# A change to a kernel

A Trainium2 kernel in raw Bass. Each change is traced through the code before it is run; then its result is given, and at the end why.

## The inputs

From the reference program:

~~~python
kernel_name = 'mk_xattn_ffn_d4_seqx_r8_c1eb67'
~~~

The reference program's inputs, by name, type and shape:

~~~text
x: float32 [4, 256, 256]
ctx_2048: float32 [4, 1601, 256]
pos_BxS2: int32 [4, 1601]
itok_BxS_4096_4607: int32 [4, 256]
L0_xattn_W_qkv: float32 [768, 256]
L0_xattn_W_o: float32 [256, 256]
L0_xattn_beta_q: float32 []
L0_xattn_beta_k: float32 []
L0_xattn_gate: float32 []
L0_xattn_log_tau: float32 []
L0_ffn_W1: float32 [8, 256, 512]
L0_ffn_b1: float32 [8, 512]
L0_ffn_W2: float32 [8, 512, 512]
L0_ffn_b2: float32 [8, 512]
L0_ffn_W3: float32 [8, 512, 256]
L0_ffn_b3: float32 [8, 256]
L0_ffn_Wg: float32 [256, 8]
L0_ffn_bg: float32 [8]
L1_xattn_Wq: float32 [2048, 256]
L1_xattn_Wk: float32 [512, 256]
L1_xattn_Wv: float32 [512, 256]
L1_xattn_Wo: float32 [256, 2048]
L1_xattn_q_norm_w: float32 [128]
L1_xattn_k_norm_w: float32 [128]
L1_ffn_weight: float32 [256, 256]
L1_ffn_scale_weight: float32 [256]
L1_ffn_bias: float32 [256]
L2_xattn_q_w: float32 [256, 256]
L2_xattn_q_b: float32 [256]
L2_xattn_k_w: float32 [256, 256]
L2_xattn_k_b: float32 [256]
L2_xattn_v_w: float32 [256, 256]
L2_xattn_v_b: float32 [256]
L2_xattn_k_img_w: float32 [256, 256]
L2_xattn_k_img_b: float32 [256]
L2_xattn_v_img_w: float32 [256, 256]
L2_xattn_v_img_b: float32 [256]
L2_xattn_o_w: float32 [256, 256]
L2_xattn_o_b: float32 [256]
L2_xattn_norm_q_w: float32 [256]
L2_xattn_norm_k_w: float32 [256]
L2_xattn_norm_k_img_w: float32 [256]
L2_ffn_Wg: float32 [256, 8]
L2_ffn_W1: float32 [8, 256, 352]
L2_ffn_W3: float32 [8, 256, 352]
L2_ffn_W2: float32 [8, 352, 256]
L2_ffn_sw1: float32 [256, 352]
L2_ffn_sw3: float32 [256, 352]
L2_ffn_sw2: float32 [352, 256]
L3_xattn_Wq: float32 [256, 2048]
L3_xattn_Wk: float32 [256, 512]
L3_xattn_Wv: float32 [256, 512]
L3_xattn_Wo: float32 [2048, 256]
L3_xattn_q_norm_w: float32 [128]
L3_xattn_k_norm_w: float32 [128]
L3_ffn_w_gate: float32 [256, 8]
L3_ffn_w_gate_up: float32 [8, 256, 256]
L3_ffn_w_down: float32 [8, 128, 256]
L3_ffn_w_sh_gate_up: float32 [256, 1024]
L3_ffn_w_sh_down: float32 [512, 256]
~~~

## The kernel

This version passes the check below. Parts that the changes do not touch are left out, as marked.

~~~python
from contextlib import ExitStack
import concourse.bass as bass
import numpy as np
from concourse import mybir
from concourse.alu_op_type import AluOpType as ALU
F32 = mybir.dt.float32
F32R = mybir.dt.float32r
I32 = mybir.dt.int32
U32 = mybir.dt.uint32
ACT = mybir.ActivationFunctionType
AX = mybir.AxisListType
P = 128
B, S, D = 4, 256, 256
CTX = 1601
CTXP = CTX + 1
DC = D // P
QT = S // P
TT = B * QT
CTILES = -(-CTX // P)
CLAST = CTX - (CTILES - 1) * P
# ... lines 21 to 24 left out
class Step:
    def __init__(self, eng, sem):
        self.eng, self.sem, self.n = eng, sem, 0
    def __call__(self, ins):
        self.n += 1
        ins.then_inc(self.sem, 1)
        self.eng.wait_ge(self.sem, self.n)
class Stage:
    def __init__(self, nc, name):
        self.nc, self.name, self.ctx, self.sems = nc, name, ExitStack(), []
    def __enter__(self):
        return self
    def __exit__(self, *exc):
        self.clear()
        self.ctx.close()
    def sb(self, name, shape, dt=F32):
        return self.ctx.enter_context(self.nc.sbuf_tensor(f"{self.name}_{name}", shape, dt))
    def sem(self, name):
        s = self.ctx.enter_context(self.nc.semaphore(f"{self.name}_{name}"))
        self.sems.append(s)
        return s
    def clear(self):
        nums = sorted(s.num for s in self.sems)
        starts = [n for n in nums if n - 1 not in nums]
        for a in starts:
# ... lines 50 to 59 stand in the diff
                pool.wait_ge(made, 1)
                pool.affine_select(out=m.ident[:, :], in_=m.ident[:, :], compare_op=ALU.not_equal, fill=1.0,
                                   base=0, pattern=[[-1, P]], channel_multiplier=1).then_inc(made, 1)
                pool.memset(m.nhalf[:, :], -0.5).then_inc(made, 1)
                pool.memset(m.onesf[:, :], 1.0).then_inc(made, 1)
# ... lines 65 to 70 stand in the diff
def batch_tokens(m, b):
    return m.x_slots[:, bass.ds(b * QT + QT, QT), :]
def token_tile(m, b, q):
    return m.x_slots[:, bass.ds(b * QT + QT + q, 1), :].rearrange("p a d -> p (a d)")
NORM_SEMS = "loaded extra step var rstd turned hi lo".split()
def norm_block(nc, st, m, x_sb, zt_hi, zt_lo, tiles, x_src, sems, scratch, extra_loads=(), name="norm"):
# ... lines 77 to 81 left out
    with nc.Block(name=name) as block:
        @block.sync
        def _(sp):
            if x_src is not None:
                sp.dma_start(x_sb[:, :, :], x_src).then_inc(loaded, 16)
            for dst, src in extra_loads:
                sp.dma_start(dst, src).then_inc(extra, 16)
            if extra_loads:
                sp.wait_ge(extra, 16 * len(extra_loads))
        @block.vector
        def _(dve):
# ... lines 93 to 105 left out
            for t in range(tiles):
                dve.tensor_scalar(z[:, t, :], x_sb[:, t, :], mv[:, t, 0:1], rstd[:, 1, t:t + 1],
                                  ALU.subtract, ALU.mult).then_inc(dstep, 1)
            step.n += tiles
            for k in range(n_banks):
                dve.wait_ge(hi_done, k + 1)
                dve.tensor_tensor(zt_lo[:, :, :].rearrange("p c n -> p (c n)")[:, k * 512:(k + 1) * 512],
                                  m.ps[:, k, :],
                                  zt_hi[:, :, :].rearrange("p c n -> p (c n)")[:, k * 512:(k + 1) * 512]
                                  .bitcast(F32), ALU.subtract).then_inc(lo_done, 1)
        @block.gpsimd
        def _(pool):
            pool.wait_ge(var_ok, 1)
            pool.tensor_tensor(rstd[:, 1, :], rstd[:, 0, :], m.nhalf[:, 0:1].to_broadcast([P, tiles]),
                               ALU.pow).then_inc(rstd_ok, 1)
        @block.tensor
        def _(pe):
            for i, (c, t) in enumerate(slots):
                pe.wait_ge(dstep, 2 * tiles + t + 1)
                ins = pe.transpose(m.ps[:, i // per, (i % per) * P:(i % per + 1) * P],
                                   z[:, t, c * P:(c + 1) * P], m.ident[:, :])
                if i % per == per - 1:
                    ins.then_inc(turned, 1)
        @block.scalar
        def _(act):
            for k in range(n_banks):
                act.wait_ge(turned, k + 1)
                act.activation(zt_hi[:, :, :].rearrange("p c n -> p (c n)")[:, k * 512:(k + 1) * 512],
                               m.ps[:, k, :], ACT.Copy).then_inc(hi_done, 1)
def split_weights(nc, st, name, parts, arrived, w_hi, w_lo, more_loads=None, pool_work=None):
    with nc.Block(name=name) as block:
        @block.sync
        def _(sp):
            for (full, _halves, src), got in zip(parts, arrived):
                sp.dma_start(full, src).then_inc(got, 16)
            if more_loads is not None:
                more_loads(sp)
        if pool_work is not None:
            @block.gpsimd
            def _(pool):
                pool_work(pool)
        @block.scalar
        def _(act):
            for (full, halves, _src), got in zip(parts, arrived):
                act.wait_ge(got, 16)
                act.activation(halves[0], full, ACT.Copy).then_inc(w_hi, 1)
        @block.vector
        def _(dve):
            for i, (full, halves, _src) in enumerate(parts):
                dve.wait_ge(w_hi, i + 1)
                dve.tensor_tensor(halves[1], full, halves[0].bitcast(F32), ALU.subtract).then_inc(w_lo, 1)
    st.clear()
def memory_attention(nc, m, w):
# ... lines 159 to 176 stand in the diff
        knob = st.sb("knob", [P, 12])
        qt = [st.sb(f"qt{i}", [P, DC, S], F32R) for i in range(2)]
        negm = st.sb("negm", [P, QT])
        raw = [st.sb(f"raw{i}", [P, QT, CTX]) for i in range(2)]
        work = st.sb("work", [P, CTX])
        best = st.sb("best", [P, 8])
        expd = st.sb("expd", [P, QT, CTX])
# ... lines 184 to 191 stand in the diff
            st.sem(n) for n in "item_ready item_hi item_rest item_free s_ready raw_ok neg_ok exp_ok mask_ok".split()]
        minus_ok, pt_turned, pt_ok, o_ready, o_hi, o_lo, y_ready, y_done = [
            st.sem(n) for n in "minus_ok pt_turned pt_ok o_ready o_hi o_lo y_ready y_done".split()]
        GATE, TAU, BQ, BK = range(4)
# ... lines 196 to 203 stand in the diff
                c, t0, t1 = TURN[k]
                a, e = t0 * P, min(t1 * P, CTX)
                return [half[:, c, a:e] for half in ct], e - a
# ... lines 207 to 251 stand in the diff
                        for c in range(DC):
                            for q in range(QT):
                                ins = pe.matmul(out[:, (c * QT + q) * P:(c * QT + q + 1) * P],
                                                z[:, q, c * P:(c + 1) * P], m.ident[:, :], start=(c + q == 0),
                                                stop=False, is_transpose=True, skip_group_check=True)
                    else:
                        pe.wait_ge(w_lo, 1)
                        pe.wait_ge(item_free, number(b, ("NX", 0)) + 1)
                        n = 0
                        for c in range(DC):
                            for s, v in HALVES:
                                ins = pe.matmul(out[:, 0:S], wr[v][:, 0, c * D + k * P:c * D + (k + 1) * P],
                                                zt[s][:, c, :], start=(n == 0), stop=(n == 3 * DC - 1))
                                n += 1
                    ins.then_inc(item_ready, 1)
# ... lines 267 to 275 stand in the diff
                    pe.wait_ge(item_hi, i + 1)
                    pe.matmul(bank(i)[:, 0:width], minus_r[:, :], hi, start=False, stop=True, skip_group_check=True)\
                      .then_inc(item_rest, 1)
# ... lines 279 to 294 stand in the diff
                                                ct[v][:, c, a:e], start=(n == 0), stop=(n == 3 * DC - 1))
                                n += 1
                    ins.then_inc(s_ready, 1)
                def turn_weights(b, q):
                    j = QT * b + q
                    pe.wait_ge(mask_ok, j + 1)
                    for k, (t0, t1) in enumerate(PT):
                        if k >= 2:
                            pe.wait_ge(pt_ok, j * len(PT) + k - 1)
                        elif j:
                            pe.wait_ge((o_lo, y_done)[k], j)
                        for t in range(t0, t1):
                            r = P if t < CTILES - 1 else CLAST
                            ins = pe.transpose(m.ps[0:r, 6 + k % 2, (t - t0) * P:(t - t0 + 1) * P],
                                               expd[:, q, t * P:t * P + r], m.ident[:, :])
                        ins.then_inc(pt_turned, 1)
                def weighted(b, q):
                    pe.wait_ge(pt_ok, len(PT) * (QT * b + q + 1))
# ... lines 313 to 319 stand in the diff
                    pe.wait_ge(w_lo, 2)
                    pe.wait_ge(o_lo, QT * b + q + 1)
                    n = 0
                    for c in range(DC):
                        for s, v in HALVES:
                            ins = pe.matmul(m.ps[:, 7, 0:D], ot[s][:, c, q * P:(q + 1) * P],
                                            wr[v][:, 1, c * D:(c + 1) * D], start=(n == 0), stop=(n == 3 * DC - 1))
                            n += 1
                    ins.then_inc(y_ready, 1)
                items(0)
                scores(0, 0)
                scores(0, 1)
# ... lines 332 to 341 stand in the diff
                    weighted(b, 1)
                    project(b, 1)
            @block.scalar
            def _(act):
                def high(b, task):
                    i = number(b, task)
                    (hi, _lo), width = parts(task)
                    act.wait_ge(item_ready, i + 1)
                    if task == ("CX", 0) and b:
                        act.wait_ge(ct_out, 32 * b)
                    act.activation(hi, bank(i)[:, 0:width], ACT.Copy).then_inc(item_hi, 1)
# ... lines 353 to 372 stand in the diff
                    if b >= 2:
                        act.wait_ge(mask_ok, j - 2 * QT + 1)
                    act.activation(raw[b % 2][:, q, :], flat2(m.ps[:, 0:4, :])[:, 0:CTX], ACT.Copy).then_inc(raw_ok, 1)
                def exp(b, q):
                    j = QT * b + q
                    act.wait_ge(neg_ok, j + 1)
                    if b:
                        act.wait_ge(pt_turned, (j - QT + 1) * len(PT))
                    act.activation(expd[:, q, :], raw[b % 2][:, q, :], ACT.Exp, bias=negm[:, q:q + 1]).then_inc(exp_ok, 1)
                def take_weights(b, q):
                    j = QT * b + q
                    for k, (t0, t1) in enumerate(PT):
                        r = P if t1 < CTILES else CLAST
                        act.wait_ge(pt_turned, j * len(PT) + k + 1)
                        act.activation(pt[0:r, t0:t1, q * P:(q + 1) * P],
                                       m.ps[0:r, 6 + k % 2, 0:(t1 - t0) * P]
                                       .rearrange("p (t n) -> p t n", n=P), ACT.Copy).then_inc(pt_ok, 1)
                def take_output(b, q):
                    act.wait_ge(o_ready, QT * b + q + 1)
                    act.activation(ot[0][:, :, q * P:(q + 1) * P], m.ps[:, 6, 0:D]
                                   .rearrange("p (c n) -> p c n", c=DC), ACT.Copy).then_inc(o_hi, 1)
                act.activation(minus_r[:, :], m.ident[:, :], ACT.Copy, scale=-1.0).then_inc(minus_ok, 1)
# ... lines 395 to 404 stand in the diff
                    if b:
# ... lines 406 to 416 stand in the diff
            @block.gpsimd
            def _(pool):
                for i in range(2):
                    pool.memset(ct[i][:, :, CTX:CTXP].bitcast(F32), 0.0).then_inc(zeroed, 1)
                for b in range(B):
                    pool.wait_ge(var_ok, b + 1)
                    pool.tensor_tensor(rstd[:, 1, :], rstd[:, 0, :], m.nhalf[:, 0:1].to_broadcast([P, QT]),
                                       ALU.pow).then_inc(rstd_ok, 1)
            @block.vector
            def _(dve):
# ... lines 427 to 435 left out
                def normalise(b):
                    dve.wait_ge(rstd_ok, b + 1)
                    if b:
                        dve.wait_ge(item_ready, number(b - 1, ("NX", 0)) + 1)
                    for q in range(QT):
                        dve.tensor_scalar(z[:, q, :], m.x[:, QT * b + q, :], mv[:, q, 0:1], rstd[:, 1, q:q + 1],
                                          ALU.subtract, ALU.mult).then_inc(z_ok, 1)
# ... lines 443 to 460 left out
                def output_low(b, q):
                    dve.wait_ge(o_hi, QT * b + q + 1)
                    dve.tensor_tensor(ot[1][:, :, q * P:(q + 1) * P],
                                      m.ps[:, 6, 0:D].rearrange("p (c n) -> p c n", c=DC),
                                      ot[0][:, :, q * P:(q + 1) * P].bitcast(F32), ALU.subtract)\
                       .then_inc(o_lo, 1)
                def add_output(b, q):
                    dve.wait_ge(y_ready, QT * b + q + 1)
# ... lines 469 to 477 stand in the diff
                step(dve.tensor_scalar(knob[:, 8:9], knob[:, 7:8], -1.0, 1.0, ALU.mult, ALU.add))
                step(dve.tensor_tensor(knob[:, 9:10], knob[:, 8:9], knob[:, BK:BK + 1], ALU.mult))
                step(dve.scalar_tensor_tensor(out=knob[:, 10:11], in0=knob[:, 7:8], scalar=knob[:, BQ:BQ + 1],
# ... lines 481 to 490 stand in the diff
                        if r == 0 and b + 1 < B:
                            row_stats(b + 1)
                        if r == 1 and b + 1 < B:
                            normalise(b + 1)
# ... lines 495 to 505 left out
                output_low(B - 1, 1)
                add_output(B - 1, 1)
HD = 128
KVH, REP = 4, 4
# ... lines 510 to 560 left out
def grouped_attention(nc, m, name, w, rope):
# ... lines 562 to 572 left out
    KB = [(t0, min(t0 + 4, KT)) for t0 in range(0, KT, 4)]
# ... lines 574 to 577 left out
    with Stage(nc, name) as st:
# ... lines 579 to 588 left out
        wf = [st.sb(f"wf{k}", [P, n]) for k, n in enumerate((DC * 2 * HD, DC * REP * HD, REP * D))]
        wr = [[st.sb(f"wr{k}{i}", [P, n], F32R) for i in range(2)]
# ... lines 591 to 617 left out
        once, zeroed = st.sem("once"), st.sem("zeroed")
        pos_in, rows_ok, angles, tab_ok = [st.sem(n) for n in "pos_in rows_ok angles tab_ok".split()]
        (x_in, ct_in, pre0, pre1, pre2, stored, w_hi, w_lo, dstep, pstep, var_ok, nrstd_ok, z_ok,
         item_ready, item_act, item_free, k_scaled, q_scaled, k_ready, q_normed, r_ready, neg_done, diag_done,
         st_ready, exp_done, seeded, pv_done, o_done, x_done, x_copied) = [st.sem(n) for n in (
# ... lines 623 to 626 left out
        with nc.Block(name=f"{name}_once") as block:
            @block.sync
            def _(sp):
                loads = [(qw[:, :], w["qw"].partition_broadcast(P)), (kw[:, :], w["kw"].partition_broadcast(P)),
                         (wf[0][:, :], w["wkv"][0]), (wf[1][:, :], w["wq"][0])]
                if rope:
                    loads.append((invf[:, :], w["inv_freq"].partition_broadcast(P)))
                for dst, src in loads:
                    sp.dma_start(dst, src).then_inc(once, 16)
                sp.wait_ge(once, 16 * len(loads))
            @block.gpsimd
            def _(pool):
                for i in range(2):
                    pool.memset(v_rows[i][:, :, HD:VW], 1.0).then_inc(zeroed, 1)
                    if NKP > NK:
                        pool.memset(kts[i][0][:, NK:NKP].bitcast(F32), 0.0).then_inc(zeroed, 1)
                if rope:
                    pool.memset(pos_i[:, :], 0).then_inc(zeroed, 1)
                pool.memset(k_rows[:, :, :], 0.0).then_inc(zeroed, 1)
                pool.memset(k_sq[:, :, :], 1.0).then_inc(zeroed, 1)
        st.clear()
        def run(label, turns, attend):
            flat = [task for turn in turns for task in turn]
            items = [t for t in flat if t[0] in ("PX", "NX", "KV", "Q", "KX", "QX", "OX", "Y", "NB")]
            number = {task: i for i, task in enumerate(items)}
# ... lines 652 to 663 left out
            def bank(task):
                return 2 + number[task] % 2
# ... lines 666 to 674 left out
            with nc.Block(name=label) as block:
                @block.sync
                def _(sp):
                    def load_positions(b):
# ... lines 679 to 681 left out
                        sp.dma_start(pos_i[CTILES - 1:CTILES, 0:CLAST],
                                     w["pos"][b:b + 1, full:CTX]).then_inc(pos_in, 16)
# ... lines 684 to 690 left out
                    def load_weights(g, k):
                        sp.dma_start(wf[k][:, :], (w["wkv"], w["wq"], w["wo"])[k][(g + 2) % KVH if k < 2 else g % KVH])\
                            .then_inc(pre[k], 16)
                    if not attend:
# ... lines 695 to 697 left out
                        sp.dma_start(x_n[:, :, :], m.x[:, 0:QT, :]).then_inc(x_in, 16)
                        for k in (0, 1):
                            sp.wait_ge(w_lo, splits[("W", KVH - 2, k)])
# ... lines 701 to 704 left out
                    def W(g, k):
                        if ("W", g + 1, k) in splits:
                            sp.wait_ge(w_lo, splits[("W", g, k)])
# ... lines 708 to 713 left out
                    def XC(g, _i):
                        b = g // KVH + 1
                        if b < B:
                            sp.wait_ge(x_copied, b)
                            sp.dma_start(x_n[:, :, :], m.x[:, b * QT:(b + 1) * QT, :]).then_inc(x_in, 16)
                    def KV(g, t):
                        if g % KVH == KVH - 2 and t == CTILES - 1 and g + KVH < GROUPS:
                            sp.wait_ge(item_ready, number[("KV", g, t)] + 1)
# ... lines 722 to 736 left out
                    sp.wait_ge(stored, 16 * (B - 1))
                @block.tensor
                def _(pe):
                    def begin(task):
                        i = number[task]
                        if i >= 2:
                            pe.wait_ge(item_free, i - 1)
                        return m.ps[:, bank(task), :]
                    def PX(g, _i):
                        out = begin(("PX", g, 0))
                        pe.wait_ge(rows_ok, turn_of_batch(g))
                        pe.transpose(out[:, 0:KT], pos_rows[:, :], m.ident[0:KT, 0:KT]).then_inc(item_ready, 1)
                    def NX(g, i):
# ... lines 750 to 756 left out
                    def KV(g, t):
                        out = begin(("KV", g, t))
                        at, r, own = tiles[t]
                        if t == 0:
                            if split_at(g, 0):
                                pe.wait_ge(w_lo, split_at(g, 0))
# ... lines 763 to 773 left out
                    def Q(g, q):
                        out = begin(("Q", g, q))
                        if split_at(g, 1):
                            pe.wait_ge(w_lo, split_at(g, 1))
                        if g in norms and q == 0:
                            pe.wait_ge(item_free, number[norms[g]] + 1)
# ... lines 780 to 787 left out
                    def KX(g, k):
                        out = begin(("KX", g, k))
                        pe.wait_ge(k_ready, normed_k[("KN", g, k)])
                        t0, t1 = KB[k]
# ... lines 792 to 810 left out
                    def Y(g, q):
                        out = begin(("Y", g, q))
                        if split_at(g, 2):
                            pe.wait_ge(w_lo, split_at(g, 2))
                        pe.wait_ge(item_free, number[("OX", g, 1)] + 1)
# ... lines 816 to 824 left out
                    def R(g, r):
# ... lines 826 to 829 left out
                        if r == 8:
                            pe.wait_ge(item_free, number[("KX", g, len(KB) - 1)] + 1)
# ... lines 832 to 843 left out
                    def scores(n):
# ... lines 845 to 887 left out
                def _(act):
                    def W(g, k):
                        if loaded(g, k):
                            act.wait_ge(pre[k], 16 * loaded(g, k))
                        if k == 2 and ("Y", g, 1) in number:
                            act.wait_ge(item_ready, number[("Y", g, 1)] + 1)
# ... lines 894 to 897 left out
                    def NX(g, i):
# ... lines 899 to 958 left out
                def _(pool):
# ... lines 960 to 964 left out
                    def KN(g, c):
                        t0, t1 = KB[c]
# ... lines 967 to 1000 left out
                def _(dve):
# ... lines 1002 to 1012 left out
                    def low(task, dst, hi, width):
                        src = begin(task)
                        dve.tensor_tensor(dst, src[:, 0:width], hi.bitcast(F32), ALU.subtract)\
                           .then_inc(item_free, 1)
# ... lines 1017 to 1025 left out
                    def NX(g, i):
# ... lines 1027 to 1048 left out
                    def KR(g, i):
                        c = i // 2
                        t0, t1 = KB[c]
# ... lines 1052 to 1174 left out
            def _(sp):
                sp.wait_ge(x_done, QT)
                sp.dma_start(m.x[:, (B - 1) * QT:B * QT, :], x_b[:, :, :]).then_inc(stored, 16)
                sp.wait_ge(stored, 16)
# ... lines 1179 to 1196 left out
            def _(act):
                for k in range(2):
                    act.wait_ge(item_ready, k + 1)
                    act.activation(ot[0][:, k * 512:(k + 1) * 512], m.ps[:, 2 + k, :], ACT.Copy).then_inc(item_act, 1)
            @block.vector
            def _(dve):
                for k in range(2):
                    dve.wait_ge(item_act, k + 1)
                    dve.tensor_tensor(ot[1][:, k * 512:(k + 1) * 512], m.ps[:, 2 + k, :],
                                      ot[0][:, k * 512:(k + 1) * 512].bitcast(F32), ALU.subtract).then_inc(item_free, 1)
                for q in range(QT):
                    dve.wait_ge(item_ready, 2 + q + 1)
                    dve.tensor_tensor(x_b[:, q, :], x_b[:, q, :], m.ps[:, 4 + q, 0:D], ALU.add).then_inc(x_done, 1)
# ... lines 1210 to 1223 left out
    def norm(self, nc, st, m, extra=()):
# ... lines 1225 to 1243 left out
        split, logits, dstep, shifted, exped, iota_ok = self.sems
        with nc.Block(name=f"{st.name}_route") as block:
            @block.scalar
            def _(act):
                act.activation(self.wg[0][:, :, :], self.wg_f[:, :, :], ACT.Copy).then_inc(split, 1)
                act.wait_ge(shifted, 1)
                act.activation(self.prob[:, :, :], self.logit[:, :, :], ACT.Exp).then_inc(exped, 1)
            @block.gpsimd
            def _(pool):
                pool.iota(self.iota_i[:, :], pattern=[[1, NE]], base=0, channel_multiplier=0).then_inc(iota_ok, 1)
# ... lines 1254 to 1311 left out
def gelu_experts(nc, m, w):
    H = 512
    HC = H // P
# ... lines 1315 to 1319 left out
    WN = cuts[4] + U
    with Stage(nc, "f0") as st:
# ... lines 1322 to 1335 left out
        after = st.sb("after", [P, NB, NE])
        of_f, of = st.sb("of_f", [P, 2, NB]), st.sb("of", [P, NB], U32)
        wf = st.sb("wf", [P, 3, WN])
        wr = [st.sb(f"wr{i}", [P, cuts[4]], F32R) for i in range(2)]
# ... lines 1340 to 1351 left out
        w_hi, w_hi2, w_lo, t_ready, zt_hi, zt_lo, h_ready, hi_done, lo_done, full_done, y_ready, y_done, added = [
# ... lines 1353 to 1356 left out
            def _(pool):
                pool.memset(got[:, 0, :], 0.0).then_inc(made, 1)
            @block.sync
            def _(sp):
                sp.wait_ge(made, 1)
                sp.dma_start(m.z_slots.rearrange("(p r) d -> p r d", p=P),
                             got[:, 0:1, :].to_broadcast([P, SLOTS // P, D])).then_inc(m.filled, 16)
# ... lines 1364 to 1369 left out
        with nc.Block(name="f0_experts") as block:
# ... lines 1371 to 1414 left out
            def _(sp):
                def load_rows(b):
                    if b >= 2:
                        sp.wait_ge(t_ready, b - 1)
                    sp.dma_start(zb[:, b % 2, :, :], m.z_slots[b * BS:(b + 1) * BS, :].rearrange("(q p) d -> p q d", p=P))\
                      .then_inc(z_in[b % 2], 16)
# ... lines 1421 to 1648 left out
def scaled_linear(nc, m, w):
    with Stage(nc, "f1") as st:
        f = FfnBase(st, m)
        wf = st.sb("wf", [P, DC, D])
        wr = [st.sb(f"wr{i}", [P, DC, D], F32R) for i in range(2)]
        scale = st.sb("scale", [P, D])
        bias = st.sb("bias", [P, D])
        w_full, w_hi, w_lo, y_ready, y_done, dstep = [
# ... lines 1657 to 1674 left out
            def _(act):
                act.wait_ge(w_full, 1)
                act.activation(wr[0][:, :, :], wf[:, :, :], ACT.Copy).then_inc(w_hi, 1)
# ... lines 1678 to 1692 left out
        self.wf = st.sb("u_wf", [P, 3, (DC * 2 + 2) * P])
        self.wr = [st.sb(f"u_wr{i}", [P, 3, (DC * 2 + 2) * P], F32R) for i in range(2)]
# ... lines 1695 to 1712 left out
            def _(sp):
                for u in loads:
                    if u >= 3:
                        sp.wait_ge(w_lo, u - 2)
                    sp.dma_start(self.wf[:, u % 3, :], src(u)).then_inc(arrived[u % 3], 16)
                for u in loads[-2:] if ahead else []:
                    sp.wait_ge(arrived[u % 3], load_count(u))
            @block.scalar
            def _(act):
                def split(u):
                    if u >= 2:
                        act.wait_ge(arrived[u % 3], load_count(u))
                    if u >= 3:
                        act.wait_ge(y_ready, TT * (u - 2))
                    act.activation(self.wr[0][:, u % 3, :], self.wf[:, u % 3, :], ACT.Copy).then_inc(w_hi, 1)
# ... lines 1728 to 1748 left out
                def split(u):
                    dve.wait_ge(w_hi, u + 1)
                    dve.tensor_tensor(self.wr[1][:, u % 3, :], self.wf[:, u % 3, :],
                                      self.wr[0][:, u % 3, :].bitcast(F32), ALU.subtract).then_inc(w_lo, 1)
# ... lines 1753 to 1838 left out
            def _(pool):
                pool.memset(comb[:, :, NE:], 1.0).then_inc(ones_ok, 1)
# ... lines 1841 to 1848 left out
def capacity_experts(nc, m, w):
    C = TOK // NE
    H = 352
    SIZES = [min(P, H - a) for a in range(0, H, P)]
    HC = len(SIZES)
    DROPPED = 4.0 * TOK
    EPB = 4
    with Stage(nc, "f2") as st:
# ... lines 1857 to 1870 left out
        wf = st.sb("wf", [P, EPB, 2 * DC * H + HC * D])
# ... lines 1872 to 1891 left out
            def _(pool):
                pool.memset(upper[:, :], 1.0).then_inc(made, 1)
                pool.wait_ge(made, 1)
                pool.affine_select(out=upper[:, :], in_=upper[:, :], compare_op=ALU.is_ge, fill=0.0, base=0,
                                   pattern=[[1, P]], channel_multiplier=-1).then_inc(made, 1)
                pool.iota(slot_i[:, :], pattern=[[1, NE * C]], base=0, channel_multiplier=0).then_inc(made, 1)
                pool.iota(row_i[:, :], pattern=[[C, NE]], base=0, channel_multiplier=1).then_inc(made, 1)
# ... lines 1899 to 1949 left out
            def _(act):
                act.activation(z_r[0][:, :, :], f.z[:, :, :], ACT.Copy).then_inc(split_z, 1)
                act.wait_ge(disp, TT)
                for c in range(DC):
                    act.activation(xd[:, c, :], flat2(m.ps[:, 1 + 2 * c:3 + 2 * c, :]), ACT.Copy).then_inc(xd_ok, 1)
# ... lines 1955 to 2059 left out
            def _(pe):
                for e in range(NE):
                    pe.wait_ge(dt_ok, e + 1)
                    for t in range(TT):
                        for i in range(2):
                            ins = pe.matmul(m.ps[:, t, 0:D], taken[:, e % 2, t * P:(t + 1) * P], oe[i][:, e, :],
                                            start=(e == 0 and i == 0), stop=(e == NE - 1 and i == 1))
                    ins.then_inc(dt_used, 1)
        st.clear()
def image_text_attention(nc, m, w):
    NH, HDS = 16, 16
    IMG = 257
    LEAST = 65
    K_HI, K_LO, NEG = 0, 2 * HDS, 3 * HDS
# ... lines 2074 to 2084 left out
    with Stage(nc, "a2") as st:
# ... lines 2086 to 2092 left out
        wr = [[st.sb(f"wr{k}{i}", [P, n], F32R) for i in range(2)] for k, n in enumerate(wide)]
# ... lines 2094 to 2106 left out
        parts = st.sb("parts", [P, QT, 4, 3])
# ... lines 2108 to 2115 left out
        w_hi, w_lo, small_in, zeroed, dstep, pstep = [st.sem(n) for n in "w_hi w_lo small_in zeroed dstep pstep".split()]
# ... lines 2117 to 2148 left out
        wf = k_rows[:, :, :].rearrange("p t d -> p (t d)")
# ... lines 2150 to 2160 left out
        ALL = KT + QT
        LOT = 4
        LEAD = 6
        PIPE = range(ALL + LEAD + 2)
        with nc.Fori(0, B) as b:
            with nc.Block(name="a2_keys") as block:
# ... lines 2167 to 2230 left out
                def _(act):
# ... lines 2232 to 2263 left out
                    for k in range(HP // 2):
                        act.wait_ge(turned, KT + k + 1)
                        dst, src = head_columns(k, m.ps[:, 4 + k, :], 0)
                        act.activation(dst, src, ACT.Copy).then_inc(ev_a, 1)
                @block.gpsimd
                def _(pool):
                    step = Step(pool, pstep)
                    pool.memset(q_st[:, :, :, NEG:].bitcast(F32), 0.0).then_inc(no_max, 1)
                    for t0 in range(0, ALL, LOT):
                        t1 = min(t0 + LOT, ALL)
                        pool.wait_ge(sq_done, t1)
# ... lines 2275 to 2282 left out
                def _(dve):
# ... lines 2284 to 2303 left out
                    def low(t):
# ... lines 2305 to 2307 left out
                        if t < KT:
                            g = tiles[t][2]
                            i = (t - FIRST[g]) % 2
                            dst, hi = (k_st[g][i][0:r, :, at:at + HDS] for at in (K_LO, K_HI))
                        else:
                            dst, hi = (q_st[:, t - KT, :, at:at + HDS] for at in (HDS, 0))
                        dve.tensor_tensor(dst, heads, hi.bitcast(F32), ALU.subtract).then_inc(lo_done, 1)
# ... lines 2315 to 2355 left out
            number = {task: k for k, task in enumerate(slots)}
# ... lines 2357 to 2359 left out
            with nc.Block(name="a2_attend") as block:
                @block.sync
                def _(sp):
                    nxt = (b + 1) % B
                    sp.dma_start(x_n[:, :, :], batch_tokens(m, nxt)).then_inc(x_in, 16)
                    for half, src in zip(ct, (m.ctx_hi, m.ctx_lo)):
                        sp.dma_start(flat2(half[:, :, :]).bitcast(F32), src[bass.ds(nxt, 1), :, :]
                                     .rearrange("a p n -> p (a n)")).then_inc(ct_in, 16)
                    sp.wait_ge(ct_in, 32)
                @block.gpsimd
                def _(pool):
                    pool.wait_ge(var_ok, 1)
                    pool.tensor_tensor(rstd[:, 1, :], rstd[:, 0, :], m.nhalf[:, 0:1].to_broadcast([P, QT]),
                                       ALU.pow).then_inc(nrstd_ok, 1)
                @block.tensor
                def _(pe):
# ... lines 2376 to 2396 left out
                    def scores(n):
# ... lines 2398 to 2429 left out
                    def NX(_i):
# ... lines 2431 to 2469 left out
                def _(act):
# ... lines 2471 to 2478 left out
                    for n in range(TURNS):
# ... lines 2480 to 2488 left out
                        if Q == QUADS - 1 and t == 5:
                            act.wait_ge(nx_ready, 1)
                            act.activation(flat2(zt[0][:, :, :]), slot(("NX", 0)), ACT.Copy).then_inc(nx_hi, 1)
                    act.wait_ge(or_turned, 1)
                    act.activation(flat2(ot[0]), slot(("OR", 0)), ACT.Copy).then_inc(or_hi, 1)
                @block.vector
                def _(dve):
# ... lines 2496 to 2523 left out
                    def row_stats():
                        dve.wait_ge(x_in, 16)
# ... lines 2526 to 2532 left out
                    def normalise():
                        dve.wait_ge(nrstd_ok, 1)
                        for q in range(QT):
                            dve.tensor_scalar(z[:, q, :], x_n[:, q, :], mv[:, q, 0:1], rstd[:, 1, q:q + 1],
                                              ALU.subtract, ALU.mult).then_inc(z_ok, 1)
                    def NX(_i):
                        dve.wait_ge(nx_hi, 1)
                        dve.tensor_tensor(flat2(zt[1][:, :, :]), slot(("NX", 0)), flat2(zt[0][:, :, :]).bitcast(F32),
                                          ALU.subtract).then_inc(nx_lo, 1)
# ... lines 2542 to 2585 left out
def lay_units(gate, up, down):
    gate, up, down = (np.asarray(a) for a in (gate, up, down))
# ... lines 2588 to 2642 left out
def run_layers(nc, m, d):
    def of(name):
        return {k[3:]: v for k, v in d.items() if k.startswith(name)}
    memory_attention(nc, m, of("a0_") | {"ctx": d["ctx"], "x": d["x"].rearrange("b (t p) d -> (b t) (p d)", p=P)})
# ... lines 2647 to 2653 left out
def build(nc, dram, out):
    class m:
        pass
    with ExitStack() as ctx:
        m.ident = ctx.enter_context(nc.sbuf_tensor("ident", [P, P], F32))
        m.ident_r = ctx.enter_context(nc.sbuf_tensor("ident_r", [P, P], F32R))
        m.ones_r = ctx.enter_context(nc.sbuf_tensor("ones_r", [P, P], F32R))
        m.onesf = ctx.enter_context(nc.sbuf_tensor("onesf", [P, P], F32))
        m.nhalf = ctx.enter_context(nc.sbuf_tensor("nhalf", [P, 1], F32))
        m.ps = ctx.enter_context(nc.psum_tensor("ps", [P, 8, 512], F32))
        m.x_slots = ctx.enter_context(nc.sbuf_tensor("x_slots", [P, QT + TT, D], F32))
        m.x = m.x_slots[:, QT:QT + TT, :]
        m.ctx_hi = nc.dram_tensor("ctx_hi", (B, P, DC * CTXP), F32, kind="Internal").ap()
        m.ctx_lo = nc.dram_tensor("ctx_lo", (B, P, DC * CTXP), F32, kind="Internal").ap()
        m.z_slots = nc.dram_tensor("z_slots", (SLOTS, D), F32, kind="Internal").ap()
        m.y_slots = nc.dram_tensor("y_slots", (SLOTS, D), F32, kind="Internal").ap()
# ... lines 2670 to 2676 stand in the diff
            with nc.Block(name="x_out") as block:
                @block.sync
                def _(sp):
                    sp.dma_start(out.rearrange("b (t p) d -> p (b t) d", p=P), m.x).then_inc(moved, 16)
                    sp.wait_ge(moved, 16)
def kernel(**inputs):
# ... lines 2683 to 2688 left out
    out = nc.dram_tensor("out_0", (B, S, D), F32, kind="ExternalOutput").ap()
# ... lines 2690 to 2692 left out
~~~

## The check

Each version is built for the chip and then run in the instruction-level simulator with its race detector on. The run must end, and the outputs must be finite and agree with the reference within bounds. A version can fail by a data race, a semaphore race, a deadlock, NaN or inf, wrong values, a read of memory that it has not written, or a refusal by the build. The simulator fills memory that was never written with NaN and refuses most reads of bytes that still belong to an earlier tile. The race detector takes semaphore waits and drains, with what follows from them, as order. Queue order serves between TensorE's matmuls and transposes, except in the row-tile case below; on another engine it does not order a compute instruction's write after an earlier compute instruction's read, whatever the distance. It also counts as data races, when nothing orders them, two engines on one PSUM bank and 32-partition quadrant, reads included; two matmuls from different row tiles of one tiling mode into one bank and quadrant; and two Pool instructions in which different Q7 cores both read or both write the same 16 partitions, the cores being counted from each operand's start partition. A wait on an engine's compute instruction covers its earlier compute instructions. Most reads of SBUF or PSUM bytes last written under another tensor's name are refused, padding included.

## Change 1, to the kernel above

~~~diff
--- before.py
+++ after.py
@@ -50,10 +50,13 @@
             e = next(n for n in range(a, a + len(nums) + 1) if n not in nums)
             self.nc.sync.sem_clear(range(a, e))
         self.nc.all_engine_barrier()
-def make_constants(nc, m):
+def make_constants(nc, m, load_first, load_weights):
     with Stage(nc, "const") as st:
         made = st.sem("made")
         with nc.Block(name="constants") as block:
+            @block.sync
+            def _(sp):
+                load_first(sp)
             @block.gpsimd
             def _(pool):
                 pool.memset(m.ident[:, :], 0.0).then_inc(made, 1)
@@ -65,6 +68,7 @@
                 pool.wait_ge(made, 4)
             @block.scalar
             def _(act):
+                load_weights(act)
                 act.wait_ge(made, 4)
                 act.activation(m.ident_r[:, :], m.ident[:, :], ACT.Copy).then_inc(made, 1)
                 act.activation(m.ones_r[:, :], m.onesf[:, :], ACT.Copy).then_inc(made, 1)
@@ -159,18 +163,19 @@
     CH = [(a, min(a + 512, CTXP)) for a in range(0, CTXP, 512)]
     ROUNDS = -(-TOPK_CTX // 8)
     AT = (TOPK_CTX - 1) % 8
-    TURN = [(c, t0, min(t0 + 4, CTILES)) for c in range(DC) for t0 in range(0, CTILES, 4)]
+    TURN = [(c, t0, min(t0 + 4, CTILES)) for t0 in range(0, CTILES, 4) for c in range(DC)]
     NT = len(TURN)
     PT = [(t0, min(t0 + 4, CTILES)) for t0 in range(0, CTILES, 4)]
     FULL = (CTILES - 1) * P
-    ITEMS = [("CX", 0), ("NX", 0)] + [("CX", k) for k in range(1, NT)] + [("Q", o) for o in range(DC)]
+    ITEMS = ([("CX", 0), ("CX", 1), ("NX", 0), ("CX", 2), ("CX", 3)] + [("Q", o) for o in range(DC)]
+             + [("CX", k) for k in range(4, NT)])
     NI = len(ITEMS)
     with Stage(nc, "a0") as st:
         zt = [st.sb(f"zt{i}", [P, DC, S], F32R) for i in range(2)]
         ct = [st.sb(f"ct{i}", [P, DC, CTXP], F32R) for i in range(2)]
         stats, mv, rstd, z = (st.sb("stats", [P, QT, 6]), st.sb("mv", [P, QT, 2]), st.sb("rstd", [P, 2, QT]),
                               st.sb("z", [P, QT, D]))
-        rows = [st.sb(f"rows{i}", [P, CTILES, D]) for i in range(2)]
+        rows = [st.sb(f"rows{i}", [P, CTILES, D]) for i in range(3)]
         wf = st.sb("wf", [P, 2, DC * D])
         wr = [st.sb(f"wr{i}", [P, 2, DC * D], F32R) for i in range(2)]
         minus_r = st.sb("minus_r", [P, P], F32R)
@@ -184,8 +189,9 @@
         rsum = st.sb("rsum", [P, 2, QT])
         pt = st.sb("pt", [P, CTILES, S])
         ot = [st.sb(f"ot{i}", [P, DC, S], F32R) for i in range(2)]
-        wq_in, wo_in, knobs_in, x_in, ct_out = [st.sem(n) for n in "wq_in wo_in knobs_in x_in ct_out".split()]
-        rows_in = [st.sem(f"rows_in{i}") for i in range(2)]
+        wq_in, wo_in, knobs_in, x_in, xs_in, ct_out = [st.sem(n) for n in "wq_in wo_in knobs_in x_in xs_in ct_out".split()]
+        rows_in = [st.sem(f"rows_in{i}") for i in range(B)]
+        first_rows = [st.sem(f"first_rows{i}") for i in range(len(PT) - 1)]
         w_scaled, w_hi, w_lo, kact, dstep, zeroed, coef_ok, var_ok, rstd_ok, z_ok = [
             st.sem(n) for n in "w_scaled w_hi w_lo kact dstep zeroed coef_ok var_ok rstd_ok z_ok".split()]
         item_ready, item_hi, item_rest, item_free, s_ready, raw_ok, neg_ok, exp_ok, mask_ok = [
@@ -196,8 +202,10 @@
         coef = knob[:, 11:12]
         def number(b, task):
             return b * NI + ITEMS.index(task)
+        def ring(i):
+            return 4 if i < NI else 2
         def bank(i):
-            return m.ps[:, 4 + i % 2, :]
+            return m.ps[:, 4 + i % ring(i), :]
         def parts(task):
             kind, k = task
             if kind == "CX":
@@ -207,45 +215,62 @@
             if kind == "NX":
                 return [flat2(half[:, :, :]) for half in zt], 512
             return [half[:, k, :] for half in qt], S
+        def load_first(sp):
+            xs = w["x"].rearrange("t (p d) -> p t d", p=P)
+            sp.dma_start(m.x[:, 0:QT, :], xs[:, 0:QT, :]).then_inc(x_in, 16)
+            for k, (t0, t1) in enumerate(PT[:-1]):
+                sp.dma_start(rows[0][:, t0:t1, :], w["ctx"][0, t0 * P:t1 * P, :].rearrange("(t p) d -> p t d", p=P))\
+                  .then_inc(first_rows[k], 16)
+            sp.dma_start(rows[0][0:CLAST, CTILES - 1, :], w["ctx"][0, FULL:CTX, :]).then_inc(rows_in[0], 16)
+            sp.dma_start(m.x[:, QT:TT, :], xs[:, QT:TT, :]).then_inc(xs_in, 16)
+        def load_weights(act):
+            for i, n in enumerate(("gate", "log_tau", "beta_q", "beta_k")):
+                act.dma_start(knob[:, i:i + 1], w[n].partition_broadcast(P)).then_inc(knobs_in, 16)
+            act.dma_start(wf[:, 0, :], w["wq"]).then_inc(wq_in, 16)
+            act.dma_start(wf[:, 1, :], w["wo"]).then_inc(wo_in, 16)
+        make_constants(nc, m, load_first, load_weights)
         with nc.Block(name="a0_all") as block:
             @block.sync
             def _(sp):
                 def load_rows(b):
-                    if b >= 2:
-                        sp.wait_ge(o_ready, QT * (b - 1))
-                    sp.dma_start(rows[b % 2][:, 0:CTILES - 1, :], w["ctx"][b, 0:FULL, :]
-                                 .rearrange("(t p) d -> p t d", p=P)).then_inc(rows_in[b % 2], 16)
-                    sp.dma_start(rows[b % 2][0:CLAST, CTILES - 1, :], w["ctx"][b, FULL:CTX, :])\
-                      .then_inc(rows_in[b % 2], 16)
-                load_rows(0)
-                sp.dma_start(m.x, w["x"].rearrange("t (p d) -> p t d", p=P)).then_inc(x_in, 16)
-                for i, n in enumerate(("gate", "log_tau", "beta_q", "beta_k")):
-                    sp.dma_start(knob[:, i:i + 1], w[n].partition_broadcast(P)).then_inc(knobs_in, 16)
-                sp.dma_start(wf[:, 0, :], w["wq"]).then_inc(wq_in, 16)
-                sp.dma_start(wf[:, 1, :], w["wo"]).then_inc(wo_in, 16)
-                load_rows(1)
-                for b in range(B):
+                    if b >= 3:
+                        sp.wait_ge(o_ready, QT * (b - 2))
+                    sp.dma_start(rows[b % 3][:, 0:CTILES - 1, :], w["ctx"][b, 0:FULL, :]
+                                 .rearrange("(t p) d -> p t d", p=P)).then_inc(rows_in[b], 16)
+                    sp.dma_start(rows[b % 3][0:CLAST, CTILES - 1, :], w["ctx"][b, FULL:CTX, :])\
+                      .then_inc(rows_in[b], 16)
+                def store(b):
                     sp.wait_ge(item_free, number(b, ("CX", NT - 1)) + 1)
                     for half, dst in zip(ct, (m.ctx_hi, m.ctx_lo)):
                         sp.dma_start(dst[b, :, :], flat2(half[:, :, :]).bitcast(F32)).then_inc(ct_out, 16)
-                    if b + 2 < B:
-                        load_rows(b + 2)
+                load_rows(1)
+                store(0)
+                load_rows(2)
+                store(1)
+                load_rows(3)
+                store(2)
+                store(3)
                 sp.wait_ge(ct_out, 32 * B)
             @block.tensor
             def _(pe):
                 def turn(b, task):
                     kind, k = task
                     i = number(b, task)
-                    if i >= 2:
-                        pe.wait_ge(item_free, i - 1)
+                    if i >= ring(i):
+                        pe.wait_ge(item_free, i - ring(i) + 1)
                     out = bank(i)
                     if kind == "CX":
                         c, t0, t1 = TURN[k]
-                        pe.wait_ge(rows_in[b % 2], 32 * (b // 2 + 1))
+                        if b:
+                            pe.wait_ge(rows_in[b], 32)
+                        elif t1 == CTILES:
+                            pe.wait_ge(rows_in[0], 16)
+                        else:
+                            pe.wait_ge(first_rows[t0 // 4], 16)
                         for t in range(t0, t1):
                             r = P if t < CTILES - 1 else CLAST
                             ins = pe.matmul(out[:, (t - t0) * P:(t - t0) * P + r],
-                                            rows[b % 2][0:r, t, c * P:(c + 1) * P], m.ident[0:r, 0:r],
+                                            rows[b % 3][0:r, t, c * P:(c + 1) * P], m.ident[0:r, 0:r],
                                             start=(t == t0), stop=False, is_transpose=True, skip_group_check=True)
                     elif kind == "NX":
                         pe.wait_ge(z_ok, QT * (b + 1))
@@ -267,9 +292,8 @@
                 def rest(b, task):
                     i = number(b, task)
                     (hi, _lo), width = parts(task)
-                    if i == 0:
+                    if i == NI:
                         pe.wait_ge(minus_ok, 1)
-                        pe.wait_ge(zeroed, 2)
                     if width % 2:
                         c, t0, _t1 = TURN[task[1]]
                         hi, width = ct[0][:, c, t0 * P:CTXP], width + 1
@@ -279,16 +303,19 @@
                 def items(b):
                     for j, task in enumerate(ITEMS):
                         turn(b, task)
-                        if j:
+                        if b and j:
                             rest(b, ITEMS[j - 1])
-                    rest(b, ITEMS[-1])
+                    if b:
+                        rest(b, ITEMS[-1])
                 def scores(b, q):
-                    if q == 0:
-                        pe.wait_ge(item_free, NI * (b + 1))
                     if QT * b + q:
                         pe.wait_ge(raw_ok, QT * b + q)
+                    elif b == 0:
+                        pe.wait_ge(zeroed, 2)
                     for k, (a, e) in enumerate(CH):
                         n = 0
+                        if q == 0:
+                            pe.wait_ge(item_free, max(number(b, ("Q", DC - 1)), number(b, ("CX", DC * (k + 1) - 1))) + 1)
                         for c in range(DC):
                             for s, v in HALVES:
                                 ins = pe.matmul(m.ps[:, k, 0:e - a], qt[s][:, c, q * P:(q + 1) * P],
@@ -313,7 +340,7 @@
                     for o in range(DC):
                         for t in range(CTILES):
                             r = P if t < CTILES - 1 else CLAST
-                            ins = pe.matmul(m.ps[:, 6, o * P:(o + 1) * P], rows[b % 2][0:r, t, o * P:(o + 1) * P],
+                            ins = pe.matmul(m.ps[:, 6, o * P:(o + 1) * P], rows[b % 3][0:r, t, o * P:(o + 1) * P],
                                             pt[0:r, t, q * P:(q + 1) * P], start=(t == 0), stop=(t == CTILES - 1))
                     ins.then_inc(o_ready, 1)
                 def project(b, q):
@@ -332,10 +359,10 @@
                 for b in range(B):
                     if b + 1 < B:
                         items(b + 1)
-                        scores(b + 1, 0)
                     turn_weights(b, 0)
                     weighted(b, 0)
                     if b + 1 < B:
+                        scores(b + 1, 0)
                         scores(b + 1, 1)
                     project(b, 0)
                     turn_weights(b, 1)
@@ -353,20 +380,15 @@
                 def low(b, task):
                     i = number(b, task)
                     (_hi, lo), width = parts(task)
-                    act.wait_ge(item_rest, i + 1)
+                    act.wait_ge(item_rest, i - NI + 1)
                     act.activation(lo, bank(i)[:, 0:width], ACT.Copy).then_inc(item_free, 1)
                 def items(b):
                     for j, task in enumerate(ITEMS):
-                        if b == 0 and task == ("Q", 0):
-                            act.wait_ge(wq_in, 16)
-                            act.wait_ge(coef_ok, 1)
-                            act.activation(wf[:, 0, :], wf[:, 0, :], ACT.Copy, scale=coef).then_inc(w_scaled, 1)
-                            act.wait_ge(w_scaled, 1)
-                            act.activation(wr[0][:, 0, :], wf[:, 0, :], ACT.Copy).then_inc(w_hi, 1)
                         high(b, task)
-                        if j:
+                        if b and j:
                             low(b, ITEMS[j - 1])
-                    low(b, ITEMS[-1])
+                    if b:
+                        low(b, ITEMS[-1])
                 def keep(b, q):
                     j = QT * b + q
                     act.wait_ge(s_ready, j + 1)
@@ -395,10 +417,15 @@
                 act.wait_ge(knobs_in, 64)
                 act.activation(knob[:, 4:5], knob[:, GATE:GATE + 1], ACT.Exp, scale=-1.0).then_inc(kact, 1)
                 act.activation(knob[:, 5:6], knob[:, TAU:TAU + 1], ACT.Exp).then_inc(kact, 1)
+                act.wait_ge(wq_in, 16)
+                act.wait_ge(coef_ok, 1)
+                act.activation(wf[:, 0, :], wf[:, 0, :], ACT.Copy, scale=coef).then_inc(w_scaled, 1)
+                act.wait_ge(w_scaled, 1)
+                act.activation(wr[0][:, 0, :], wf[:, 0, :], ACT.Copy).then_inc(w_hi, 1)
                 items(0)
-                keep(0, 0)
                 act.wait_ge(wo_in, 16)
                 act.activation(wr[0][:, 1, :], wf[:, 1, :], ACT.Copy).then_inc(w_hi, 1)
+                keep(0, 0)
                 exp(0, 0)
                 keep(0, 1)
                 for b in range(B):
@@ -406,11 +433,11 @@
                         exp(b, 0)
                     if b + 1 < B:
                         items(b + 1)
-                        keep(b + 1, 0)
                     take_weights(b, 0)
                     take_output(b, 0)
                     exp(b, 1)
                     if b + 1 < B:
+                        keep(b + 1, 0)
                         keep(b + 1, 1)
                     take_weights(b, 1)
                     take_output(b, 1)
@@ -469,9 +496,17 @@
                     dve.scalar_tensor_tensor(out=m.x[:, QT * b + q, :], in0=m.ps[:, 7, 0:D],
                                              scalar=rsum[:, 1, q:q + 1], in1=m.x[:, QT * b + q, :], op0=ALU.mult,
                                              op1=ALU.add).then_inc(y_done, 1)
+                def first_low(task):
+                    i = number(0, task)
+                    (hi, lo), width = parts(task)
+                    dve.wait_ge(item_hi, i + 1)
+                    dve.tensor_tensor(lo, bank(i)[:, 0:width], hi.bitcast(F32), ALU.subtract).then_inc(item_free, 1)
+                def weight_low(i):
+                    dve.wait_ge(w_hi, i + 1)
+                    dve.tensor_tensor(wr[1][:, i, :], wf[:, i, :], wr[0][:, i, :].bitcast(F32), ALU.subtract)\
+                       .then_inc(w_lo, 1)
                 dve.wait_ge(x_in, 16)
                 row_stats(0)
-                normalise(0)
                 dve.wait_ge(kact, 2)
                 step(dve.tensor_scalar(knob[:, 6:7], knob[:, 4:5], 1.0, None, ALU.add))
                 step(dve.reciprocal(knob[:, 7:8], knob[:, 6:7]))
@@ -481,10 +516,12 @@
                                               in1=knob[:, 9:10], op0=ALU.mult, op1=ALU.add))
                 dve.scalar_tensor_tensor(out=knob[:, 11:12], in0=knob[:, 10:11], scalar=D ** -0.5,
                                          in1=knob[:, 5:6], op0=ALU.mult, op1=ALU.mult).then_inc(coef_ok, 1)
-                for i in range(2):
-                    dve.wait_ge(w_hi, i + 1)
-                    dve.tensor_tensor(wr[1][:, i, :], wf[:, i, :], wr[0][:, i, :].bitcast(F32), ALU.subtract)\
-                       .then_inc(w_lo, 1)
+                normalise(0)
+                weight_low(0)
+                for task in ITEMS:
+                    first_low(task)
+                weight_low(1)
+                dve.wait_ge(xs_in, 16)
                 for b in range(B):
                     for r in range(ROUNDS):
                         largest(b, 0, r)
@@ -2670,7 +2707,6 @@
         m.filled, m.sent = (ctx.enter_context(nc.semaphore(n)) for n in ("filled", "sent"))
         m.w_in = [ctx.enter_context(nc.semaphore(f"expert_in{i}")) for i in range(3)]
         m.fetched = [ctx.enter_context(nc.semaphore(f"fetched{i}")) for i in range(8)]
-        make_constants(nc, m)
         run_layers(nc, m, dram)
         with Stage(nc, "xout") as st:
             moved = st.sem("moved")
~~~

### Trace

1. The hunks in order.
- `make_constants` gains a sync body and an Act `load_weights`.
- `TURN` and `ITEMS` are reordered, and `rows` gets three buffers.
- Semaphores `xs_in`, `rows_in[2..3]` and `first_rows[0..2]` are added, and `ring(i)` chooses banks.
- `load_first` and `load_weights` are added, and `make_constants` moves inside stage a0.
- The sync loop becomes `load_rows`/`store` calls. PE waits are rewritten in `turn`, `rest` and `scores`, and `items` calls `rest` only under `if b`.
- `scores(b+1, 0)` and `keep(b+1, 0)` move later.
- Act drops `low` in batch 0, while DVE gains `first_low` and `weight_low`.
- The old `make_constants(nc, m)` call goes.

2. Space. `CTILES` = 13, so `rows` grows by 13·256·4 = 13312 bytes. The a0 tensors come to about 151000 bytes and the printed globals to about 12300. The total, near 163300, is well under the roughly 208 KiB usable.

3. Constants and early loads. Does clearing `made` disturb DMAs still in flight? The const stage owns only `made`, and the loads increment a0 semaphores, which are cleared at the end of a0. `ident` is still finished in the constants block before `a0_all`. The Act loads are plain fp32 copies, and the Trainium skill (DMA page) lets Act issue these. `knobs_in` gets 4·16 = 64, which matches its wait.

4. Load counts. `PT` is (0,4),(4,8),(8,12),(12,13). `first_rows[0..2]` get 16 each, indexed by `t0 // 4` = 0, 1, 2. The 65-row tail gives `rows_in[0]` its 16. For `b` ≥ 1 two DMAs give 32, as waited. No load of one batch can fill another's count.

5. Order of items. The new `TURN` is k0=(0,0,4), k1=(1,0,4), k2=(0,4,8), through k7=(1,12,13). `ITEMS` is CX0, CX1, NX, CX2, CX3, Q0, Q1, CX4..CX7, so `NI` = 11. All eight turns appear once.

6. Bank ring. Items 0..10 use banks 4,5,6,7,4,5,6,7,4,5,6. Item 4 waits `item_free` ≥ 1, and item 10 waits ≥ 7, which frees item 6. At the switch, item 11 uses bank 5 with `ring` = 2 and waits ≥ 10, so item 9, its last user, is free. Item 12 uses bank 4 and waits ≥ 11. Can `turn_weights(0, 0)` hit bank 6 or 7 while DVE reads item 10 or 7? `scores(0, 0)` already waited `item_free` ≥ 11 on PE, so no.

7. Two engines increment `item_free`: DVE 11 times, then Act. Could Act's first arrive early? `low(1, CX0)` needs `item_rest` ≥ 1, and PE issues that rest only after `turn(1, CX1)`, which waited `item_free` ≥ 11. The increments are ordered. `i - NI + 1` is 1 for item 11 and 33 for item 43, equal to the number of rests.

8. Batch 0 low halves. `high` signals `item_hi`; `first_low` waits for it, subtracts and frees. Act and DVE therefore never read the same item's bank together. DVE takes one PSUM and one SBUF input, and width 65 is acceptable for it. The value `ps - hi` is what the added `-hi` matmul gave. The batch 0 transposes keep `stop=False` with no later stopping matmul. Does Q0 in bank 5 inherit item 1's sum? Its first matmul has `start=True`, which by the Trainium skill (PSUM page) clears the bank's bits and overwrites, and `last_mm` has no hardware effect. The earlier transposes carry `skip_group_check=True`. How the group check treats Q0 here is not printed; no refusal follows from the lines.

9. First-batch start. Act waits `knobs_in`, gives `kact` 2, then waits `coef_ok`. DVE does `row_stats(0)`, waits `kact`, gives `coef_ok`, then runs `normalise(0)` and `weight_low(0)`. Act's `w_hi` needs only `coef_ok`. PE items 0 and 1 go ahead, NX waits `z_ok` ≥ 2, and Q0 waits `w_lo` ≥ 1 and `item_free` ≥ 3. No cycle. `weight_low(1)` waits `w_hi` 2, which Act gives after `items(0)` and before `keep(0, 0)`.

10. The zero column. `rest` lost `pe.wait_ge(zeroed, 2)`, yet `store(0)` reads all 1602 columns. Is the Pool memset ordered before the store? The store waits `item_free` ≥ 11 from DVE. DVE passed `rstd_ok` ≥ 1 in `normalise(0)`, and that Pool instruction follows both memsets, so the wait covers them. PE waits `zeroed` itself before the scores, and `rest(1, ...)` comes later.

11. Scores by chunk. k=0 waits max(6,1)+1 = 7, k=1 waits 7, k=2 waits 9, k=3 waits 11, plus 11b. Chunk k reads 512 columns of both c, exactly turns 2k and 2k+1, and Q1 covers `qt`. The DVE increments follow `item_hi`, so the high halves are covered. For q=1 the PE has already waited.

12. Overwriting `ct`, `qt` and `zt`. Item 11's `item_ready` follows `scores(0, 1)` on PE, covering its reads. CX0 is still the first item, and it waits `ct_out` ≥ 32b. `minus_ok` is awaited at i = 11, the first rest.

13. Sync sequence. `load_rows(2)` writes fresh `rows[2]`. `load_rows(3)` overwrites `rows[0]` after `o_ready` ≥ 2, which covers both `weighted(0, q)`. `store(1)` needs `item_free` ≥ 22, obtained in loop b=0. `store(2)` needs 33, while `items(2)` needs only the earlier loads. No cycle. All `% 2` uses of `rows` became `% 3`, including in `weighted`.

14. x. Batch 0 statistics read `m.x[:, 0:QT]` under `x_in`. DVE waits `xs_in` before the loop that calls `row_stats(1)`.

15. Moved scores and keep. `scores(1, 0)` waits `raw_ok` 2, which `keep(0, 1)` gives before the loop. `scores(1, 1)` waits 3 from `keep(1, 0)`, now behind `exp(0, 1)`, which needs `neg_ok` 2. So `scores(1, 1)`, ahead of `project(0, 0)` on PE, newly depends on DVE's negated maximum for (0,1). Could DVE block in `add_output(0, 0)` first? The deciding lines 443 to 460 and 495 to 505 are left out. The printed lines do not establish that DVE waits there before giving `neg_ok`. In the last batch neither call exists.

16. Later trips. `keep(2, 0)` waits `mask_ok` 1 and `keep(2, 1)` waits 2, both preceded on Act by `exp(0, 1)`. Banks 0 to 3 stay guarded by `raw_ok`, including at `scores(3, 0)`, which waits 6.

17. The forecast is a pass. The riskiest new access is `store(0)` reading the memset column, closed by `dve.wait_ge(rstd_ok, b + 1)`. The leftover doubts are the unprinted DVE interleaving and the never-stopped transposes. Neither shows a failure in the printed code.

Verdict before the run: it passes the check (chance of passing: 80 in 100).

### Result

The version passed the check. It also gave the right result on a Trainium2 chip.

## Why change 1 passed

A near version deadlocked:

~~~text
DeadlockException: Deadlock detected!
simulate(): machine quiescent with 21 timeline(s) still parked — deadlock:
  core 0 I-1140: parked on SemWait { wait: SyncWait { sync_type: semaphore, id: 138, ant_name: Some("a0_item_rest"), wait_mode: sem_ge_imm, wait_value: Some(12), wait_reg: None }, receive_overhead_ns: 8 }
  core 0 I-114: parked on SemWait { wait: SyncWait { sync_type: semaphore, id: 139, ant_name: Some("a0_item_free"), wait_mode: sem_ge_imm, wait_value: Some(22), wait_reg: None }, receive_overhead_ns: 0 }
[cut]
~~~

From that version to this one:

~~~diff
--- before.py
+++ after.py
@@ -381,5 +381,5 @@
                     i = number(b, task)
                     (_hi, lo), width = parts(task)
-                    act.wait_ge(item_rest, i + 1)
+                    act.wait_ge(item_rest, i - NI + 1)
                     act.activation(lo, bank(i)[:, 0:width], ACT.Copy).then_inc(item_free, 1)
                 def items(b):
~~~

Batch 0 now sends no `rest`: PE guards it with `if b and j:` and `if b:`, and DVE's `first_low` takes the low halves. `item_rest` therefore counts only from item `NI` = 11, while items stay numbered from 0.

The waiter's target must drop by 11, and `act.wait_ge(item_rest, i - NI + 1)` does that. For item 11 it waits for 1, which the first `rest` gives. For item 43 it waits for 33, and batches 1 to 3 send 3·11 = 33 rests.

The near version kept `i + 1`. Its message shows a wait on `a0_item_rest` for 12, which is item 11. PE has sent one rest by then. To go on it needs `turn` of item 13, which waits `item_free` ≥ 13 - 2 + 1 = 12. That increment is Act's own `low` for item 11, so the two wait on each other. The second parked wait, `a0_item_free` ≥ 22, is `store(1)`: `number(1, ("CX", 7))` = 21, plus 1. It is a victim.

The rule comes from the code: where each increment adds 1, as on `item_rest` here, a wait meant for one event asks for the number of increments that its semaphore has received, since any clear, once that event has happened; a higher value works only if the further increments do not depend on the wait. The message confirms it. The other handovers also hold: the single `item_free` count passes from DVE to Act at 11, behind the `item_free` ≥ 11 wait in `turn` of item 12.

The trace in hindsight. Step 7 decided it: it recounted `item_rest` as 1 for item 11 and 33 for item 43, and showed why Act's first `item_free` cannot come early. Step 11's "Chunk k reads 512 columns of both c" is false for k=3: that chunk is columns 1536 to 1602, so 66. Its waits of 7, 7, 9 and 11 are right. Step 13's "`items(2)` needs only the earlier loads" is false: `high(2, ("CX", 0))` also waits `ct_out` ≥ 64, so it needs `store(0)` and `store(1)`; both precede `store(2)`, so "No cycle" stands. Step 9's "Act's `w_hi` needs only `coef_ok`" leaves out `wq_in`, which the load in `load_weights` gives. The pass and the chip run settle the doubts of steps 8 and 15: the check accepted transposes that no matmul stops, and DVE's unprinted order did not block `neg_ok`. Step 15 rested on left-out lines. Step 17 named the zero column as riskiest; its closing line is sound, but the near version broke at the `item_rest` count instead.

To carry over. When a change stops some iterations from incrementing a semaphore, recount every wait on it from the first iteration that still increments, and check the first and last targets against the number of increments.
